# A change to a kernel

A Trainium2 kernel in raw Bass. Each change is traced through the code before it is run; then its result is given, and at the end why.

## The inputs

From the reference program:

~~~python
kernel_name = 'mk_xattn_ffn_d1_seqx_r8_6cf414'
~~~

The reference program's inputs, by name, type and shape:

~~~text
x: float32 [2, 512, 128]
ctx_1024: float32 [2, 77, 128]
L0_xattn_Wq: float32 [128, 128]
L0_xattn_bq: float32 [128]
L0_xattn_Wk: float32 [128, 128]
L0_xattn_bk: float32 [128]
L0_xattn_Wv: float32 [128, 128]
L0_xattn_bv: float32 [128]
L0_ffn_gate_w: float32 [128, 8]
L0_ffn_gate_b: float32 [8]
L0_ffn_w1: float32 [8, 128, 512]
L0_ffn_b1: float32 [8, 512]
L0_ffn_w2: float32 [8, 512, 128]
L0_ffn_b2: float32 [8, 128]
~~~

## The kernel

This version passes the check below. Parts that the changes do not touch are left out, as marked.

~~~python
from contextlib import ExitStack
import concourse.bass as bass
from concourse import mybir
F32 = mybir.dt.float32
BF16 = mybir.dt.bfloat16
F16 = mybir.dt.float16
U32 = mybir.dt.uint32
I32 = mybir.dt.int32
ALU = mybir.AluOpType
ACT = mybir.ActivationFunctionType
AX_X = mybir.AxisListType.X
P = 128
EPS = 1e-5
LOG_TINY = -87.33654
BIG = 4096.0
def xattn_moe_kernel(nc, x, ctx_in, Wq, bq, Wk, bk, Wv, bv, gate_w, gate_b, w1, b1, w2, b2, out):
    B, SQ, D = x.shape
    SKV = ctx_in.shape[1]
    E, _, H = w1.shape
    N = B * SQ
    I = SQ // P
    T = B * I
    S = E - 1
    J = S + T
    C = H // P
    SCALE = 1.0 / float(D) ** 0.5
    EXT = D + E
    ROW = EXT + 2
    RING = 8
    LOG_I, LOG_T, LOG_SQ = (n.bit_length() - 1 for n in (I, T, SQ))
    assert D == P and H == C * P and SKV <= P and B == 2 and E == 8 and T == S + 1
    assert (I, T, SQ) == (1 << LOG_I, 1 << LOG_T, 1 << LOG_SQ)
    rows_dram = nc.dram_tensor("token_rows", [N, ROW], F32).ap()
    with ExitStack() as ctx:
        def sb(name, shape, dt=F32):
            return ctx.enter_context(nc.sbuf_tensor(name, shape, dt))
        def sem(name):
            return ctx.enter_context(nc.semaphore(name))
        bank = [ctx.enter_context(nc.psum_tensor(f"bank{i}", [P, 512], F32)) for i in range(8)]
        x_sb = sb("x_sb", [P, B, I, EXT])
        ctx_sb = sb("ctx_sb", [SKV, B, D])
# ... lines 42 to 45 left out
        w1_sb = sb("w1_sb", [P, E, H])
        w2_sb = sb("w2_sb", [P, E, C, D])
        b1_sb, b1T = sb("b1_sb", [E * C, P]), sb("b1T", [P, E, C])
        w1_more = sb("w1_more", [P, T, H])
        ident = sb("ident", [P, P])
        centre = sb("centre", [P, P])
        before = sb("before", [P, P], BF16)
        ones_bf = sb("ones_bf", [P, P], BF16)
        half = sb("half", [P, I])
        slot_iota = sb("slot_iota", [P, T // 2, P, 2], F16)
        e_iota = sb("e_iota", [P, E])
        j_iota = sb("j_iota", [P, T])
        j_less_e = sb("j_less_e", [1, T, E])
        thr = sb("thr", [P, T])
        skip0 = sb("skip0", [1, T + 1, E], BF16)
        token = sb("token", [P, T])
        minus_e = sb("minus_e", [P, E + 1])
        warm = sb("warm", [1, 1])
        ctxT, wqT = sb("ctxT", [P, B, SKV]), sb("wqT", [P, P])
# ... lines 65 to 70 left out
        xn, xT = sb("xn", [P, B, I, D]), sb("xT", [P, B, I, P])
        p_sb, pn_sb = sb("p_sb", [P, B, I, SKV]), sb("pn_sb", [P, B, I, SKV])
        nsmax, ssum, sinv = (sb(n, [P, B, I]) for n in ("nsmax", "ssum", "sinv"))
        pT = sb("pT", [SKV, B, I, P])
        rows = sb("rows", [P, B, I, ROW])
        stats2, varp2, rstd2 = sb("stats2", [P, T, 6]), sb("varp2", [P, T]), sb("rstd2", [P, T])
        zr = sb("zr", [P, T, E])
        z, zd, ez = sb("z", [P, T, E]), sb("zd", [P, T, E]), sb("ez", [P, T, E])
        top, top_at = sb("top", [P, T, 8]), sb("top_at", [P, T, 8], U32)
        gap, second, pick = sb("gap", [P, T]), sb("second", [P, T]), sb("pick", [P, T])
        first_best, weight, weighted = (sb(n, [P, T]) for n in ("first_best", "weight", "weighted"))
        esum, inv_esum = sb("esum", [P, T]), sb("inv_esum", [P, T])
        r3, f3 = sb("r3", [P, T, E]), sb("f3", [P, T, E])
        chosen = sb("chosen", [P, T + 1, E], BF16)
        ntile, first = sb("ntile", [P, E + 1]), sb("first", [P, E + 1])
        cmp8, cmpj = sb("cmp8", [P, E, T]), sb("cmpj", [1, T, E])
        expert_f = sb("expert_f", [1, T])
        table = sb("table", [1, T + 1], I32)
        rtok, lo, hi = sb("rtok", [P, T], I32), sb("lo", [P, T], I32), sb("hi", [P, T], I32)
        ftok, tile_of = sb("ftok", [P, T]), sb("tile_of", [P, T])
        own_tile, from_own = sb("own_tile", [P, T]), sb("from_own", [P, T])
        moved = sb("moved", [P, T])
        chosen_token, chosen_first = sb("chosen_token", [P, T, S], F16), sb("chosen_first", [P, T], F16)
        rank16, lo16 = sb("rank16", [P, T], F16), sb("lo16", [P, T], F16)
        own_hot, home_hot, late_hot = (sb(n, [P, T // 2, P, 2], F16) for n in ("own_hot", "home_hot", "late_hot"))
# ... lines 96 to 121 left out
        pool_chain, dve_chain = sem("pool_chain"), sem("dve_chain")
# ... lines 123 to 133 left out
        xg_ready, x1_ready, zd_ready, ez_ready = (sem(n) for n in ("xg_ready", "x1_ready", "zd_ready", "ez_ready"))
        pick_ready, weight_ready, esum_ready = sem("pick_ready"), sem("weight_ready"), sem("esum_ready")
        top_ready, own_hot_ready, chosen_first_ready = sem("top_ready"), sem("own_hot_ready"), sem("chosen_first_ready")
        chosen_ready, rank_ps, chosen_token_ready, scale_ready, parts_ready = (sem(n) for n in (
            "chosen_ready", "rank_ps", "chosen_token_ready", "scale_ready", "parts_ready"))
        rows_stored = sem("rows_stored")
        own_ps, own_scale_ready, own_scale_ps = (sem(n) for n in ("own_ps", "own_scale_ready", "own_scale_ps"))
        hit_ready, late_ps = sem("hit_ready"), sem("late_ps")
        src_ready, dst_ready, table_ready = sem("src_ready"), sem("dst_ready"), sem("table_ready")
        late_src_ready = sem("late_src_ready")
        home_hot_ready, home_ps = sem("home_hot_ready"), sem("home_ps")
        neg_ident_ready, mean_parts_ready = sem("neg_ident_ready"), sem("mean_parts_ready")
        high_ready, high_gone, mid_ready, mid_gone, low_ready = (sem(n) for n in (
            "high_ready", "high_gone", "mid_ready", "mid_gone", "low_ready"))
        gathered = [sem(f"gathered{k}") for k in range(RING)]
        w1_copied = [sem(f"w1_copied{k}") for k in range(T)]
        late_stored = [sem(f"late_stored{j}") for j in range(T, J)]
        xs_ready, xsT_ps, xsT_ready, y_ps, y_ready, y_stored = (sem(n) for n in (
            "xs_ready", "xsT_ps", "xsT_ready", "y_ps", "y_ready", "y_stored"))
        xb2_ready = sem("xb2_ready")
        act_h_ps, act_h_ready, dve_h_ps, dve_h_ready = (sem(n) for n in (
            "act_h_ps", "act_h_ready", "dve_h_ps", "dve_h_ready"))
# ... lines 156 to 160 left out
        def s_tile(b, i, n=SKV + E):
            return s_bank[b][:, i * (SKV + E):i * (SKV + E) + n]
        def x1_tile(b, i):
            return bank[4 + 2 * b + i // 2][:, (i % 2) * EXT:(i % 2 + 1) * EXT]
        def expert_of(engine, j):
            return None if j < S else engine.value_load(table[0:1, j - S:j - S + 1], min_val=0, max_val=E - 1)
        def w1_of(j, c):
            return (w1_sb[:, j + 1] if j < S else w1_more[:, j - S])[:, c * P:(c + 1) * P]
        def w2_of(j, e, c):
            return w2_sb[:, j + 1, c, :] if j < S else w2_sb[:, bass.ds(e, 1), c, :].rearrange("p a d -> p (a d)")
        def b1_of(j, e, c):
            return b1T[:, j + 1, c:c + 1] if j < S else b1T[:, bass.ds(e, 1), c:c + 1].rearrange("p a c -> p (a c)")
        def b2_of(j, e):
            return b2_wide[:, j + 1, :] if j < S else b2_wide[:, bass.ds(e, 1), :].rearrange("p a d -> p (a d)")
        xsT_bank = [bank[6], bank[0]]
        act_h_bank, dve_h_bank = [bank[4], bank[2]], [bank[5], bank[3]]
        y_bank = [bank[7], bank[1]]
        HALF = C // 2
        def landed(j):
            return 16 * (j // RING + (1 if j % RING else 0))
        home_bank = bank[7][:, 0:D + 1]
        own_slot, own_slot_scale = bank[3][:, 0:S], bank[6][:, 0:3 * S].rearrange("p (k j) -> p k j", k=3)
        late_slot = bank[1][:, 0:5 * T].rearrange("p (k j) -> p k j", k=5)
        WARM_START, WARM_CTX, WARM_WQ, WARM_ROUTER, WARM_PART, WARM_RANK, WARM_HOME, WARM_TURN = 28, 9, 5, 24, 5, 22, 6, 5
        block = ctx.enter_context(nc.Block())
        @block.sync
        def _(sp):
            sp.dma_start(x_sb[:, 0, :, 0:D], x_dram[0]).then_inc(x_loaded[0], 16)
            sp.dma_start(x_sb[:, 1, :, 0:D], x_dram[1]).then_inc(x_loaded[1], 16)
            sp.dma_start(bk_sb[:, :], bk.rearrange("(d a) -> d a", a=1)).then_inc(bk_loaded, 16)
            sp.dma_start(bq_sb[:, :], bq.rearrange("(d a) -> d a", a=1)).then_inc(bq_loaded, 16)
            sp.dma_start(gw_sb[:, :], gate_w).then_inc(gw_loaded, 16)
            sp.dma_start(bv_col[:, :], bv.rearrange("(d a) -> d a", a=1)).then_inc(bv_col_loaded, 16)
            sp.dma_start(bv_wide[:, 0:D], bv.rearrange("(a d) -> a d", a=1).to_broadcast([SKV, D])).then_inc(bv_wide_loaded, 16)
            sp.dma_start(gb_sb[:, :], gate_b.rearrange("(a e) -> a e", a=1).to_broadcast([P, E])).then_inc(gate_loaded, 16)
            sp.dma_start(b1_sb[:, :], b1.rearrange("e (c q) -> (e c) q", q=P)).then_inc(b1_loaded, 16)
            for lo_e, hi_e in ((1, E // 2), (E // 2, E)):
                sp.dma_start(w1_sb[:, lo_e:hi_e], w1[lo_e:hi_e].rearrange("e d h -> d e h")).then_inc(experts_loaded, 16)
                for e in range(lo_e, hi_e):
                    sp.dma_start(w2_sb[:, e], w2[e].rearrange("(c p) d -> p c d", p=P)).then_inc(experts_loaded, 16)
            sp.dma_start(b2_wide[:, :, :], b2.rearrange("e d -> (e d)").rearrange("(a f) -> a f", a=1)
                         .to_broadcast([P, E * D])).then_inc(b2_loaded, 16)
            sp.wait_ge(rows_stored, 16 * B)
            sp.dma_start(w1_sb[:, 0], w1[0]).then_inc(expert0_loaded, 16)
            sp.dma_start(w2_sb[:, 0], w2[0].rearrange("(c p) d -> p c d", p=P)).then_inc(expert0_loaded, 16)
            sp.wait_ge(table_ready, 1)
            tiles = sp.value_load(table[0:1, T:T + 1], min_val=T, max_val=J)
            def copy_w1(k):
                e = sp.value_load(table[0:1, k:k + 1], min_val=0, max_val=E - 1)
                sp.dma_start(w1_more[:, k, :], w1_sb[:, bass.ds(e, 1), :].rearrange("p a h -> p (a h)")).then_inc(
                    w1_copied[k], 16)
            sp.wait_ge(experts_loaded, 16 * (2 + S))
            sp.wait_ge(expert0_loaded, 32)
            sp.wait_ge(gathered[1], 16)
            copy_w1(0)
            with ExitStack() as more:
                for j in range(T, J):
                    more.enter_context(sp.If(tiles > j))
                    copy_w1(j - S)
            sp.wait_ge(y_stored, 16 * T)
            with ExitStack() as more:
                for j in range(T, J):
                    more.enter_context(sp.If(tiles > j))
                    sp.wait_ge(late_stored[j - T], 16)
        @block.gpsimd
        def _(pool):
            made = [0]
            def step(ins):
                made[0] += 1
                ins.then_inc(pool_chain, 1)
            step(pool.memset(ident[:, :], 0.0))
            pool.memset(ones_bf[:, :], 1.0).then_inc(ones_bf_ready, 1)
            pool.wait_ge(pool_chain, 1)
            pool.affine_select(out=ident[:, :], in_=ident[:, :], compare_op=ALU.not_equal, fill=1.0, base=0,
                               pattern=[[-1, P]], channel_multiplier=1).then_inc(ident_ready, 1)
            step(pool.memset(centre[:, :], -1.0 / D))
            pool.wait_ge(pool_chain, made[0])
            pool.affine_select(out=centre[:, :], in_=centre[:, :], compare_op=ALU.not_equal, fill=1.0 - 1.0 / D, base=0,
                               pattern=[[-1, P]], channel_multiplier=1).then_inc(centre_ready, 1)
            pool.memset(neg_ident[:, :], 0.0).then_inc(neg_ident_ready, 1)
            pool.wait_ge(neg_ident_ready, 1)
            pool.affine_select(out=neg_ident[:, :], in_=neg_ident[:, :], compare_op=ALU.not_equal, fill=-1.0, base=0,
                               pattern=[[-1, P]], channel_multiplier=1).then_inc(neg_ident_ready, 1)
            pool.memset(bv_wide[:, D:], 0.0).then_inc(bv_pad_ready, 1)
            step(pool.memset(before[:, :], 1.0))
            step(pool.memset(half[:, :], -0.5))
            step(pool.memset(skip0[:, :, 1:], 0.0))
            step(pool.memset(skip0[:, :, 0:1], float(P)))
            pool.wait_ge(pool_chain, made[0])
            def inverse_root(src, dst, b, at):
                pool.wait_ge(var_ready, at)
                t = slice(b * I, (b + 1) * I)
                pool.tensor_tensor(dst[:, t], src[:, t], half[:, :], ALU.pow).then_inc(rstd_ready, 1)
            for b in range(B):
                inverse_root(varp, rstd, b, b + 1)
            pool.affine_select(out=before[:, :], in_=before[:, :], compare_op=ALU.is_gt, fill=0.0, base=0,
                               pattern=[[1, P]], channel_multiplier=-1)
            pool.memset(minus_e[:, :], -1.0)
            pool.memset(ntile[:, 0:1], 0.0)
            pool.memset(chosen[:, T, :], 0.0)
            for at, pattern, base, step_p in (
                    (slot_iota[:, :, :, :], [[0, T // 2], [1, P], [0, 2]], 0, 0), (e_iota[:, :], [[1, E]], 0, 0),
                    (j_iota[:, :], [[1, T]], S, 0), (j_less_e[:, :, :], [[1, T], [-1, E]], S - 1, 0), (thr[:, :], [[P, T]], P, 0),
                    (token[:, :].rearrange("p (b i) -> p b i", b=B), [[SQ, B], [1, I]], 1, I),
                    (token_part[:, :, 0].rearrange("p (b i) -> p b i", b=B), [[SQ, B], [0, I]], 0, I),
                    (token_part[:, :, 1].rearrange("p (b i) -> p b i", b=B), [[0, B], [1, I]], 1, 0)):
                last = pool.iota(at, pattern=pattern, base=base, channel_multiplier=step_p,
                                 allow_small_or_imprecise_dtypes=True)
            last.then_inc(consts_ready, 1)
            for b in range(B):
                inverse_root(varp2, rstd2, b, B + b + 1)
            def split(value, parts, spare):
                step(pool.tensor_copy(parts[:, :, 0], value))
                pool.wait_ge(pool_chain, made[0])
                step(pool.tensor_tensor(parts[:, :, 1], value, parts[:, :, 0], ALU.subtract))
                step(pool.tensor_tensor(spare[:, :], value, parts[:, :, 0], ALU.subtract))
                pool.wait_ge(pool_chain, made[0])
                return pool.tensor_tensor(parts[:, :, 2], spare[:, :], parts[:, :, 1], ALU.subtract)
            split(rows[:, :, :, EXT].rearrange("p b i -> p (b i)"), x_part[:, :, :, D], mean_rest).then_inc(mean_parts_ready, 1)
            pool.wait_ge(top_ready, T)
            pool.tensor_tensor(zd[:, :, :], top[:, :, :], top[:, :, 0].unsqueeze(2).to_broadcast([P, T, 8]),
                               ALU.subtract).then_inc(zd_ready, 1)
            pool.wait_ge(chosen_ready, 1)
            pool.tensor_tensor(chosen_token[:, :, :], chosen[:, 0:T, 1:], token[:, :].unsqueeze(2).to_broadcast([P, T, S]),
                               ALU.mult).then_inc(chosen_token_ready, 1)
            pool.wait_ge(weight_ready, 1)
            step(pool.tensor_tensor(weighted[:, :], weight[:, :], rstd2[:, :], ALU.mult))
            pool.wait_ge(pool_chain, made[0])
            pool.wait_ge(esum_ready, 1)
            pool.tensor_tensor(scale[:, :], weighted[:, :], inv_esum[:, :], ALU.mult).then_inc(scale_ready, 1)
            pool.wait_ge(scale_ready, 1)
            split(scale[:, :], scale_part, rest).then_inc(parts_ready, 1)
            def gather(j):
                pool.indirect_dma_start(gat[:, j, :], None, rows_dram,
                                        bass.IndirectOffsetOnAxis(src_row[:, j:j + 1], 0)).then_inc(gathered[j % RING], 16)
            def scatter(j):
                pool.wait_ge(y_ready, j + 1)
                pool.indirect_dma_start(out_dram, bass.IndirectOffsetOnAxis(dst_row[:, j:j + 1], 0), y_sb[:, j, :], None,
                                        bounds_check=N - 1, oob_is_err=False).then_inc(
                                            y_stored if j < T else late_stored[j - T], 16)
# ... lines 301 to 310 left out
            def gather_ahead(j):
                if landed(j) > 16:
                    pool.wait_ge(gathered[j % RING], landed(j) - 16)
                gather(j)
# ... lines 315 to 327 left out
        def _(act):
# ... lines 329 to 334 left out
            act.wait_ge(ctxT_ps, 1)
            act.copy(ctxT[:, :, :], bank[0][:, 0:B * SKV].rearrange("p (b s) -> p b s", b=B)).then_inc(ctxT_ready, 1)
            act.wait_ge(bq_loaded, 16)
            act.mul(bq_share[:, :], bq_sb[:, :], 1.0 / D).then_inc(bq_share_ready, 1)
# ... lines 339 to 345 left out
            def evict_pairs(b, to, banks, rows_n, done, ready):
                for h in range(I // 2):
                    act.wait_ge(done, 2 * b + h + 1)
                    act.copy(to[:, b, 2 * h:2 * h + 2], banks[b][h][0:rows_n, 0:2 * P]
                             .rearrange("p (i q) -> p i q", i=2)).then_inc(ready, 1)
            def evict_xT(b):
                for h in range(I // 2):
                    act.wait_ge(xT_ps, 2 * b + h + 1)
                    act.activation(xT[:, b, 2 * h:2 * h + 2], xT_bank[b][h][:, 0:2 * P].rearrange("p (i q) -> p i q", i=2),
                                   ACT.Identity, bias=1.0).then_inc(xT_ready, 1)
            act.wait_ge(sw_ps, 1)
            act.mul(score_w[:, :, 0:SKV], bank[3][:, 0:B * SKV].rearrange("p (b s) -> p b s", b=B), SCALE).then_inc(
                score_w_ready, 1)
            evict_xT(0)
            act.wait_ge(vT_ps, 1)
            act.wait_ge(bv_col_loaded, 16)
            act.activation(vT[:, :, :], bank[2][:, 0:B * SKV].rearrange("p (b s) -> p b s", b=B), ACT.Identity,
                           bias=bv_col[:, 0:1]).then_inc(vT_ready, 1)
            evict_xT(1)
            def exp_scores(b):
                act.wait_ge(max_ready, b + 1)
                act.wait_ge(xg_ready, b + 1)
                for i in range(I):
                    act.activation(p_sb[:, b, i], s_tile(b, i, SKV), ACT.Exp, bias=nsmax[:, b, i:i + 1],
                                   accum_out=ssum[:, b, i:i + 1]).then_inc(p_ready, 1)
            exp_scores(0)
            exp_scores(1)
            evict_pairs(0, pT, pT_bank, SKV, pT_ps, pT_ready)
            evict_pairs(1, pT, pT_bank, SKV, pT_ps, pT_ready)
            for k in range(2 * B):
                act.wait_ge(stats_ready, k + 1)
                act.copy(rows[:, k // 2, k % 2 * 2:k % 2 * 2 + 2, 0:EXT],
                         bank[4 + k][:, 0:2 * EXT].rearrange("p (i d) -> p i d", i=2)).then_inc(x1_ready, 1)
            for b in range(B):
                act.wait_ge(x1_ready, 2 * (b + 1))
                act.wait_ge(var_ready, B + b + 1)
                act.dma_start(rows_store[b], rows[:, b].rearrange("p i c -> p (i c)")).then_inc(rows_stored, 16)
            def keep_part(k, part):
                return act.copy(x_part[:, 2 * k:2 * k + 2, part, 0:D],
                                bank[4 + k][:, 0:2 * EXT].rearrange("p (i d) -> p i d", i=2)[:, :, 0:D])
            for k in range(2 * B):
                keep_part(k, 0).then_inc(high_ready, 1)
            for k in range(2 * B):
                act.wait_ge(high_gone, k + 1)
                keep_part(k, 1).then_inc(mid_ready, 1)
            act.wait_ge(zd_ready, 1)
            act.activation(ez[:, :, :], zd[:, :, :], ACT.Exp).then_inc(ez_ready, 1)
            for k in range(2 * B):
                act.wait_ge(mid_gone, k + 1)
                keep_part(k, 2).then_inc(low_ready, 1)
            def copy_xsT(j):
                act.wait_ge(xsT_ps, j + 1)
                act.copy(xsT[:, j % 2], xsT_bank[j % 2][:, 0:P]).then_inc(xsT_ready, 1)
            def relu_half(j):
                e = expert_of(act, j)
                act.wait_ge(act_h_ps, j + 1)
                for c in range(HALF):
                    act.activation(hT[:, j % 2, c], act_h_bank[j % 2][:, c * P:(c + 1) * P], ACT.Relu,
                                   bias=b1_of(j, e, c)).then_inc(act_h_ready, 1)
            def step_and_next(j):
                if j == 0:
                    relu_half(0)
                    copy_xsT(1)
                elif j + 1 < T:
                    copy_xsT(j + 1)
                    relu_half(j)
                elif j + 1 < J:
                    with act.If(tiles <= j + 1):
                        relu_half(j)
                    with act.Else():
                        copy_xsT(j + 1)
                        relu_half(j)
                        step_and_next(j + 1)
                else:
                    relu_half(j)
# ... lines 421 to 427 left out
        def _(dve):
            made = [0]
            def step(ins):
                made[0] += 1
                ins.then_inc(dve_chain, 1)
                return made[0]
            def settled(at=None):
                dve.wait_ge(dve_chain, made[0] if at is None else at)
            def over_e(a, n=E):
                return a.unsqueeze(2).to_broadcast([a.shape[0], a.shape[1], n])
            def over_t(a, n=T):
                return a.unsqueeze(1).to_broadcast([a.shape[0], n, a.shape[1]])
            def over_slots(a):
                return a[:, :].rearrange("p (h u) -> p h u", u=2).unsqueeze(2).to_broadcast([P, T // 2, P, 2])
            def variance(src, b, stats, mv, varp):
# ... lines 443 to 450 left out
            def normalize(t):
                dve.tensor_scalar(xn[:, t // I, t % I], x_sb[:, t // I, t % I, 0:D], mv[:, t, 0:1], rstd[:, t:t + 1],
                                  ALU.subtract, ALU.mult).then_inc(xn_ready, 1)
# ... lines 454 to 473 left out
            def softmax(b):
                dve.wait_ge(p_ready, I * (b + 1))
                step(dve.reciprocal(sinv[:, b], ssum[:, b]))
                settled()
                dve.tensor_tensor(pn_sb[:, b], p_sb[:, b], over_e(sinv[:, b], SKV), ALU.mult).then_inc(pn_ready, 1)
# ... lines 479 to 488 left out
            def first_stats(k):
                t = 2 * k
                dve.wait_ge(x1_ps, k + 1)
                dve.bn_stats(stats2[:, t, :], x1_tile(t // I, t % I)[:, 0:D])
            def second_stats(k):
                t = 2 * k + 1
                dve.bn_stats(stats2[:, t, :], x1_tile(t // I, t % I)[:, 0:D]).then_inc(stats_ready, 1)
            def pair_mean(k):
                dve.wait_ge(stats_ready, k + 1)
                for t in (2 * k, 2 * k + 1):
                    at = step(dve.bn_aggr(rows[:, t // I, t % I, EXT:], stats2[:, t, :]))
                return at
            def batch_variance(b, means_at):
                settled(means_at)
                ts = slice(b * I, (b + 1) * I)
                dve.tensor_scalar(varp2[:, ts], rows[:, b, :, EXT + 1], EPS, None, ALU.add).then_inc(var_ready, 1)
            for k in range(2):
                first_stats(k)
# ... lines 507 to 517 left out
            def normalized_logits(b):
                dve.wait_ge(x1_ready, 2 * (b + 1))
                dve.wait_ge(rstd_ready, B + b + 1)
                ts = slice(b * I, (b + 1) * I)
                return step(dve.tensor_tensor(zr[:, ts, :], rows[:, b, :, D:EXT], over_e(rstd2[:, ts], E), ALU.mult))
            def logits(b, zr_at):
                ts = slice(b * I, (b + 1) * I)
                settled(zr_at)
                return step(dve.tensor_tensor(z[:, ts, :], zr[:, ts, :], over_t(gb_sb[:, :], I), ALU.add))
            def best_of(b, z_at):
                settled(z_at)
                for t in range(b * I, (b + 1) * I):
                    dve.max(top[:, t, :], z[:, t, :]).then_inc(top_ready, 1)
            def indices(t):
                dve.wait_ge(top_ready, t + 1)
                return step(dve.max_index(top_at[:, t, :], top[:, t, :], z[:, t, :]))
# ... lines 534 to 536 left out
            for t in range(I - 2):
                indices(t)
            zr_at = normalized_logits(1)
            indices(I - 2)
            z_at = logits(1, zr_at)
            indices(I - 1)
            best_of(1, z_at)
            for t in range(I, T):
                indices(t)
            step(dve.tensor_tensor(gap[:, :], top[:, :, 1], top[:, :, 0], ALU.subtract))
            settled()
            step(dve.scalar_tensor_tensor(out=second[:, :], in0=gap[:, :], scalar=LOG_TINY, in1=top_at[:, :, 1],
                                          op0=ALU.is_gt, op1=ALU.mult))
            settled()
            dve.tensor_tensor(pick[:, :], second[:, :], top_at[:, :, 0], ALU.max).then_inc(pick_ready, 1)
            dve.wait_ge(pick_ready, 1)
            dve.tensor_tensor(chosen[:, 0:T, :], over_t(e_iota[:, :]), over_e(pick[:, :]),
                              ALU.is_equal).then_inc(chosen_ready, 1)
            dve.tensor_scalar(chosen_first[:, :], pick[:, :], 1.0, None, ALU.is_equal).then_inc(chosen_first_ready, 1)
            first_at = step(dve.tensor_tensor(first_best[:, :], second[:, :], top_at[:, :, 0], ALU.is_le))
            dve.wait_ge(ez_ready, 1)
            esum_at = step(dve.tensor_reduce(esum[:, :], ez[:, :, :], AX_X, ALU.add))
            settled(first_at)
            dve.tensor_tensor(weight[:, :], first_best[:, :], ez[:, :, 1], ALU.max).then_inc(weight_ready, 1)
            settled(esum_at)
            dve.reciprocal(inv_esum[:, :], esum[:, :]).then_inc(esum_ready, 1)
            rank = bank[2][:, 0:(T + 1) * E].rearrange("p (t e) -> p t e", e=E)
            dve.wait_ge(rank_ps, 1)
            step(dve.tensor_tensor(r3[:, :, :], rank[:, 0:T, :], chosen[:, 0:T, :], ALU.mult))
            settled()
            with nc.allow_low_precision("ranks are whole numbers below 2**11"):
                rank_at = step(dve.tensor_reduce(rank16[:, :], r3[:, :, :], AX_X, ALU.add))
            settled(rank_at)
            dve.tensor_tensor(own_hot[:, :, :, :], slot_iota[:, :, :, :], over_slots(rank16), ALU.is_equal).then_inc(own_hot_ready, 1)
            dve.wait_ge(own_hot_ready, 1)
            dve.wait_ge(chosen_first_ready, 1)
            dve.tensor_tensor(home_hot[:, :, :, :], own_hot[:, :, :, :], over_slots(chosen_first), ALU.mult).then_inc(home_hot_ready, 1)
            dve.wait_ge(own_ps, 1)
            dve.tensor_scalar(src_row[:, 0:S], own_slot, -1.0, 0.0, ALU.add, ALU.max).then_inc(src_ready, 1)
            dve.wait_ge(parts_ready, 1)
            dve.tensor_tensor(own_scale[:, :, :, :], chosen[:, 0:T, 1:].unsqueeze(2).to_broadcast([P, T, 3, S]),
                              scale_part[:, :, :].unsqueeze(3).to_broadcast([P, T, 3, S]), ALU.mult).then_inc(own_scale_ready, 1)
            rtok_at = step(dve.tensor_copy(rtok[:, :], rank16[:, :]))
            own_tile_at = step(dve.tensor_scalar(own_tile[:, :], pick[:, :], -1.0, None, ALU.add))
            settled(rtok_at)
            hi_at = step(dve.tensor_single_scalar(hi[:, :], rtok[:, :], P.bit_length() - 1, ALU.arith_shift_right))
            empty_at = step(dve.tensor_scalar(empty[:, 0:S], own_slot, 0.0, BIG, ALU.is_equal, ALU.mult))
            cmp_at = step(dve.tensor_tensor(cmp8[:, :, :], over_e(rank[:, T, :], T), over_t(thr[:, :], E), ALU.is_gt))
            settled(empty_at)
            step(dve.scalar_tensor_tensor(out=dst_row[:, 0:S], in0=own_slot, scalar=-1.0, in1=empty[:, 0:S],
                                          op0=ALU.add, op1=ALU.add))
            settled(cmp_at)
# ... lines 589 to 604 left out
            def home_rows():
                dve.wait_ge(home_ps, 1)
                settled(own_sum_at)
                dve.tensor_scalar(xs[:, 0], home_bank[:, 0:D], home_bank[:, D:D + 1], slot_scale[:, 0:1], ALU.subtract,
                                  ALU.mult).then_inc(xs_ready, 1)
            def late_hot_rows():
                settled(moved_at)
                tile_at = step(dve.tensor_tensor(tile_of[:, :], from_own[:, :], moved[:, :], ALU.add))
                dve.tensor_tensor(late_hot[:, :, :, :], slot_iota[:, :, :, :], over_slots(lo16), ALU.is_equal)
                settled(tile_at)
                return step(dve.tensor_tensor(hit[:, :, :], over_e(tile_of[:, :], T), over_t(j_iota[:, :]), ALU.is_equal))
            def late_hits(hit_at):
                settled(hit_at)
                dve.tensor_tensor(hit_part[:, :, :, :], hit[:, :, :].unsqueeze(2).to_broadcast([P, T, 5, T]),
                                  token_part[:, :, :].unsqueeze(3).to_broadcast([P, T, 5, T]), ALU.mult).then_inc(hit_ready, 1)
            def late_rows():
                dve.wait_ge(late_ps, 1)
                row_at = step(dve.tensor_reduce(late_row[:, :], late_slot[:, 0:2].rearrange("p k j -> p j k"), AX_X, ALU.add))
                step(dve.tensor_reduce(slot_scale[:, S:], late_slot[:, 2:].rearrange("p k j -> p j k"), AX_X,
                                       ALU.add))
                settled(row_at)
                dve.tensor_scalar(src_row[:, S:], late_row[:, :], -1.0, 0.0, ALU.add, ALU.max).then_inc(late_src_ready, 1)
            def late_goals():
                empty_at = step(dve.tensor_scalar(empty[:, S:], late_row[:, :], 0.0, BIG, ALU.is_equal, ALU.mult))
                settled(empty_at)
                dve.scalar_tensor_tensor(out=dst_row[:, S:], in0=late_row[:, :], scalar=-1.0, in1=empty[:, S:],
                                         op0=ALU.add, op1=ALU.add).then_inc(dst_ready, 1)
            def late_table():
                step(dve.tensor_tensor(cmpj[:, :, :], over_t(first[0:1, 1:]), j_less_e[:, :, :], ALU.is_le))
                tiles_at = step(dve.tensor_scalar(table[:, T:T + 1], first[0:1, E:E + 1], float(E), None, ALU.add))
                settled(tiles_at - 1)
                expert_at = step(dve.tensor_reduce(expert_f[:, :], cmpj[:, :, :], AX_X, ALU.add))
                settled(expert_at)
                dve.tensor_scalar(table[:, 0:T], expert_f[:, :], float(E - 1), None, ALU.min).then_inc(table_ready, 1)
            def scale_rows(j):
                dve.wait_ge(gathered[j % RING], landed(j))
                dve.tensor_scalar(xs[:, j % 2], gat[:, j, 0:D], gat[:, j, EXT:EXT + 1], slot_scale[:, j:j + 1], ALU.subtract,
                                  ALU.mult).then_inc(xs_ready, 1)
            def relu_half(j):
                e = expert_of(dve, j)
                dve.wait_ge(dve_h_ps, j + 1)
                for c in range(HALF, C):
                    dve.tensor_scalar(hT[:, j % 2, c], dve_h_bank[j % 2][:, (c - HALF) * P:(c - HALF + 1) * P],
                                      b1_of(j, e, c), 0.0, ALU.add, ALU.max).then_inc(dve_h_ready, 1)
            def add_b2(j):
                e = expert_of(dve, j)
                if j >= 2:
                    dve.wait_ge(y_ready, j - 1)
                dve.tensor_tensor(xb2[:, j % 2], home_bank[:, 0:D] if j == 0 else gat[:, j, 0:D], b2_of(j, e), ALU.add).then_inc(xb2_ready, 1)
            def add_residual(j):
                dve.wait_ge(xb2_ready, j + 1)
                dve.wait_ge(y_ps, j + 1)
                dve.tensor_tensor(y_sb[:, j, :], y_bank[j % 2][:, 0:D], xb2[:, j % 2], ALU.add).then_inc(y_ready, 1)
            def step_and_next(j):
                if j == 0:
                    relu_half(0)
                    scale_rows(1)
                    late_hits(hit_at)
                elif j == 1:
                    scale_rows(2)
                    late_rows()
                    dve.wait_ge(xsT_ps, 2)
                    relu_half(1)
                    scale_rows(3)
                    late_goals()
                    late_table()
                elif j == 2:
                    relu_half(2)
                    add_b2(1)
                    add_residual(0)
                elif j + 1 < T:
                    scale_rows(j + 1)
                    add_b2(j - 1)
                    add_residual(j - 2)
                    relu_half(j)
                elif j + 1 < J:
                    with dve.If(tiles <= j + 1):
                        finish(j)
                    with dve.Else():
                        scale_rows(j + 1)
                        add_b2(j - 1)
                        add_residual(j - 2)
                        relu_half(j)
                        step_and_next(j + 1)
                else:
                    finish(j)
            def finish(j):
                add_b2(j - 1)
                add_residual(j - 2)
                relu_half(j)
                add_b2(j)
                add_residual(j - 1)
                add_residual(j)
            dve.wait_ge(b2_loaded, 16)
            home_rows()
            add_b2(0)
            hit_at = late_hot_rows()
            for j in range(S):
                step_and_next(j)
            dve.wait_ge(table_ready, 1)
            tiles = dve.value_load(table[0:1, T:T + 1], min_val=T, max_val=J)
            step_and_next(S)
        @block.tensor
        def _(pe):
            def keep_warm(n, to):
                for _ in range(n):
                    pe.matmul(to[:, 0:P], ones_bf[:, :], ones_bf[:, :], start=True, stop=True)
# ... lines 712 to 721 left out
            ctxT_all = ctxT[:, :, :].rearrange("p b s -> p (b s)")
            pe.matmul(bank[2][:, 0:B * SKV], wk_sb[:, :], ctxT_all, start=True, stop=True).then_inc(kT_ps, 1)
            pe.wait_ge(centre_ready, 1)
            pe.wait_ge(wq_loaded, 16)
            pe.matmul(bank[1][:, 0:P], wq_sb[:, :], centre[:, :], start=True, stop=True).then_inc(wqT_ps, 1)
            keep_warm(WARM_WQ, bank[7])
            pe.wait_ge(gw_loaded, 16)
            pe.matmul(bank[4][:, 0:E], centre[:, :], gw_sb[:, :], start=True, stop=True).then_inc(gwc_ps, 1)
            pe.wait_ge(kT_ready, 1)
            pe.wait_ge(wqT_ready, 1)
            pe.matmul(bank[3][:, 0:B * SKV], wqT[:, :], kT[:, :, :].rearrange("p b s -> p (b s)"),
                      start=True, stop=True).then_inc(sw_ps, 1)
            def transpose_pair(b, h):
                for i in (2 * h, 2 * h + 1):
                    pe.wait_ge(xn_ready, b * I + i + 1)
                    ins = pe.transpose(xT_bank[b][h][:, i % 2 * P:(i % 2 + 1) * P], xn[:, b, i], ident[:, :])
                ins.then_inc(xT_ps, 1)
# ... lines 739 to 745 left out
            def values(b):
                pe.matmul(v_bank[0:SKV, b * EXT:b * EXT + D], ctxT[:, b, :], wv_sb[:, :], start=True, stop=True)
            transpose_pair(0, 0)
            pe.wait_ge(wv_loaded, 16)
            pe.matmul(bank[2][:, 0:B * SKV], wv_sb[:, :], ctxT_all, start=True, stop=True).then_inc(vT_ps, 1)
            transpose_pair(0, 1)
            pe.wait_ge(gwc_ready, 1)
# ... lines 753 to 773 left out
            def add_x(b):
                pe.wait_ge(xg_ready, b + 1)
                for i in range(I):
                    pe.matmul(x1_tile(b, i), ident[:, :], x_sb[:, b, i, :], start=i % 2 == 0, stop=False,
                              skip_group_check=True)
            def attend_pair(b, h):
                pe.wait_ge(pT_ready, 2 * b + h + 1)
                for i in (2 * h, 2 * h + 1):
                    ins = pe.matmul(x1_tile(b, i), pT[:, b, i], v_sb[:, b], start=False, stop=True, skip_group_check=True)
                ins.then_inc(x1_ps, 1)
# ... lines 784 to 792 left out
            keep_warm(WARM_ROUTER, bank[2])
            def take_off(k, part):
                pe.matmul(bank[4 + k][:, 0:2 * EXT].rearrange("p (i d) -> p i d", i=2)[:, :, 0:D], neg_ident[:, :],
                          x_part[:, 2 * k:2 * k + 2, part, 0:D], start=False, stop=True, skip_group_check=True).then_inc(
                              high_gone if part == 0 else mid_gone, 1)
            pe.wait_ge(neg_ident_ready, 2)
# ... lines 799 to 814 left out
                          start=False, stop=False, skip_group_check=True)
            pe.matmul(rank, before[:, :], chosen[:, :, :].rearrange("p t e -> p (t e)"), start=False, stop=True,
                      skip_group_check=True).then_inc(rank_ps, 1)
            keep_warm(WARM_RANK, bank[0])
            pe.wait_ge(own_hot_ready, 1)
            pe.wait_ge(chosen_token_ready, 1)
            for t in range(T):
                ins = pe.matmul(own_slot, own_hot[:, t // 2, :, t % 2], chosen_token[:, t], start=t == 0, stop=t == T - 1)
            ins.then_inc(own_ps, 1)
            pe.wait_ge(home_hot_ready, 1)
            pe.wait_ge(mean_parts_ready, 1)
            pe.wait_ge(low_ready, 2 * B)
            def bring_home(part):
                for t in part:
                    for k in range(3):
                        ins = pe.matmul(home_bank, home_hot[:, t // 2, :, t % 2], x_part[:, t, k, :],
                                        start=t == 0 and k == 0, stop=t == T - 1 and k == 2)
                return ins
            bring_home(range(T // 2))
            pe.wait_ge(own_scale_ready, 1)
            for t in range(T):
                ins = pe.matmul(own_slot_scale.rearrange("p k j -> p (k j)"), own_hot[:, t // 2, :, t % 2],
                                own_scale[:, t].rearrange("p k j -> p (k j)"), start=t == 0, stop=t == T - 1)
            ins.then_inc(own_scale_ps, 1)
            bring_home(range(T // 2, T)).then_inc(home_ps, 1)
            keep_warm(WARM_HOME, bank[0])
            def turn_x(j):
                pe.wait_ge(xs_ready, j + 1)
                pe.transpose(xsT_bank[j % 2][:, 0:P], xs[:, j % 2], ident[:, :]).then_inc(xsT_ps, 1)
            def layer1(j):
                if j >= S:
                    pe.wait_ge(w1_copied[j - S], 16)
                pe.wait_ge(xsT_ready, j + 1)
                for c in range(C):
                    to, at, done = ((act_h_bank, c, act_h_ps) if c < HALF else (dve_h_bank, c - HALF, dve_h_ps))
                    ins = pe.matmul(to[j % 2][:, at * P:(at + 1) * P], w1_of(j, c), xsT[:, j % 2], start=True, stop=True)
                    if c in (HALF - 1, C - 1):
                        ins.then_inc(done, 1)
            def late_slots():
                pe.wait_ge(hit_ready, 1)
                for t in range(T):
                    ins = pe.matmul(late_slot.rearrange("p k j -> p (k j)"), late_hot[:, t // 2, :, t % 2],
                                    hit_part[:, t].rearrange("p k j -> p (k j)"), start=t == 0, stop=t == T - 1)
                ins.then_inc(late_ps, 1)
            def layer2(j):
                e = expert_of(pe, j)
                if j == S:
                    pe.wait_ge(expert0_loaded, 32)
                if j == 0:
                    pe.wait_ge(xb2_ready, 1)
                elif j == 1:
                    pe.wait_ge(late_src_ready, 1)
                else:
                    pe.wait_ge(y_ready, j - 1)
                for c in range(C):
                    if c < HALF:
                        pe.wait_ge(act_h_ready, HALF * j + c + 1)
                    else:
                        pe.wait_ge(dve_h_ready, (C - HALF) * j + c - HALF + 1)
                    ins = pe.matmul(y_bank[j % 2][:, 0:D], hT[:, j % 2, c], w2_of(j, e, c), start=c == 0, stop=c == C - 1)
                    if j == 0 and c == HALF - 1:
                        turn_x(1)
                ins.then_inc(y_ps, 1)
            def step_and_next(j):
                if j == 0:
                    turn_x(0)
                    keep_warm(WARM_TURN, bank[0])
                    layer1(0)
                    layer2(0)
                elif j == 1:
                    late_slots()
                    layer1(1)
                    turn_x(2)
                elif j + 1 < T:
                    layer1(j)
                    turn_x(j + 1)
                    layer2(j - 1)
                elif j + 1 < J:
                    layer1(j)
                    with pe.If(tiles <= j + 1):
                        layer2(j - 1)
                        layer2(j)
                    with pe.Else():
                        turn_x(j + 1)
                        layer2(j - 1)
                        step_and_next(j + 1)
                else:
                    layer1(j)
                    layer2(j - 1)
                    layer2(j)
# ... lines 905 to 910 left out
_INS = ['x', 'ctx_1024', 'L0_xattn_Wq', 'L0_xattn_bq', 'L0_xattn_Wk', 'L0_xattn_bk', 'L0_xattn_Wv', 'L0_xattn_bv',
        'L0_ffn_gate_w', 'L0_ffn_gate_b', 'L0_ffn_w1', 'L0_ffn_b1', 'L0_ffn_w2', 'L0_ffn_b2']
def kernel(**inputs):
# ... lines 914 to 919 left out
    for name in _INS:
        a = _np.ascontiguousarray(inputs[name])
        arrays[f"in_{name}"] = a
        args.append(nc.dram_tensor(f"in_{name}", a.shape, _mybir.dt.from_np(a.dtype), kind="ExternalInput").ap())
    shape = inputs['x'].shape
    args.append(nc.dram_tensor("out_0", shape, _mybir.dt.float32, kind="ExternalOutput").ap())
# ... lines 926 to 929 left out
~~~

## The check

Each version is built for the chip and then run in the instruction-level simulator with its race detector on. The run must end, and the outputs must be finite and agree with the reference within bounds. A version can fail by a data race, a semaphore race, a deadlock, NaN or inf, wrong values, a read of memory that it has not written, or a refusal by the build. The simulator fills memory that was never written with NaN and refuses most reads of bytes that still belong to an earlier tile.

## Change 1, to the kernel above

~~~diff
--- before.py
+++ after.py
@@ -27,8 +27,10 @@
     EXT = D + E
     ROW = EXT + 2
     RING = 8
+    FAR = 2048
     LOG_I, LOG_T, LOG_SQ = (n.bit_length() - 1 for n in (I, T, SQ))
     assert D == P and H == C * P and SKV <= P and B == 2 and E == 8 and T == S + 1
+    assert N + P < FAR
     assert (I, T, SQ) == (1 << LOG_I, 1 << LOG_T, 1 << LOG_SQ)
     rows_dram = nc.dram_tensor("token_rows", [N, ROW], F32).ap()
     with ExitStack() as ctx:
@@ -52,7 +54,7 @@
         before = sb("before", [P, P], BF16)
         ones_bf = sb("ones_bf", [P, P], BF16)
         half = sb("half", [P, I])
-        slot_iota = sb("slot_iota", [P, T // 2, P, 2], F16)
+        lo_iota, slot_iota = sb("lo_iota", [P, P], F16), sb("slot_iota", [P, T // 2, P, 2], F16)
         e_iota = sb("e_iota", [P, E])
         j_iota = sb("j_iota", [P, T])
         j_less_e = sb("j_less_e", [1, T, E])
@@ -77,10 +79,10 @@
         zr = sb("zr", [P, T, E])
         z, zd, ez = sb("z", [P, T, E]), sb("zd", [P, T, E]), sb("ez", [P, T, E])
         top, top_at = sb("top", [P, T, 8]), sb("top_at", [P, T, 8], U32)
-        gap, second, pick = sb("gap", [P, T]), sb("second", [P, T]), sb("pick", [P, T])
+        second, pick = sb("second", [P, T]), sb("pick", [P, T])
         first_best, weight, weighted = (sb(n, [P, T]) for n in ("first_best", "weight", "weighted"))
         esum, inv_esum = sb("esum", [P, T]), sb("inv_esum", [P, T])
-        r3, f3 = sb("r3", [P, T, E]), sb("f3", [P, T, E])
+        f3 = sb("f3", [P, T, E])
         chosen = sb("chosen", [P, T + 1, E], BF16)
         ntile, first = sb("ntile", [P, E + 1]), sb("first", [P, E + 1])
         cmp8, cmpj = sb("cmp8", [P, E, T]), sb("cmpj", [1, T, E])
@@ -143,6 +145,7 @@
         late_src_ready = sem("late_src_ready")
         home_hot_ready, home_ps = sem("home_hot_ready"), sem("home_ps")
         neg_ident_ready, mean_parts_ready = sem("neg_ident_ready"), sem("mean_parts_ready")
+        lo_iota_ready, slot_iota_ready = sem("lo_iota_ready"), sem("slot_iota_ready")
         high_ready, high_gone, mid_ready, mid_gone, low_ready = (sem(n) for n in (
             "high_ready", "high_gone", "mid_ready", "mid_gone", "low_ready"))
         gathered = [sem(f"gathered{k}") for k in range(RING)]
@@ -181,7 +184,7 @@
         home_bank = bank[7][:, 0:D + 1]
         own_slot, own_slot_scale = bank[3][:, 0:S], bank[6][:, 0:3 * S].rearrange("p (k j) -> p k j", k=3)
         late_slot = bank[1][:, 0:5 * T].rearrange("p (k j) -> p k j", k=5)
-        WARM_START, WARM_CTX, WARM_WQ, WARM_ROUTER, WARM_PART, WARM_RANK, WARM_HOME, WARM_TURN = 28, 9, 5, 24, 5, 22, 6, 5
+        WARM_START, WARM_CTX, WARM_WQ, WARM_ROUTER, WARM_PART, WARM_RANK, WARM_HOME, WARM_TURN = 28, 9, 5, 40, 3, 17, 10, 5
         block = ctx.enter_context(nc.Block())
         @block.sync
         def _(sp):
@@ -253,13 +256,18 @@
                 pool.tensor_tensor(dst[:, t], src[:, t], half[:, :], ALU.pow).then_inc(rstd_ready, 1)
             for b in range(B):
                 inverse_root(varp, rstd, b, b + 1)
-            pool.affine_select(out=before[:, :], in_=before[:, :], compare_op=ALU.is_gt, fill=0.0, base=0,
+            pool.iota(lo_iota[:, :], pattern=[[1, P]], base=-FAR, channel_multiplier=0,
+                      allow_small_or_imprecise_dtypes=True).then_inc(lo_iota_ready, 1)
+            step(pool.affine_select(out=before[:, :], in_=before[:, :], compare_op=ALU.is_gt, fill=0.0, base=0,
+                                    pattern=[[1, P]], channel_multiplier=-1))
+            pool.wait_ge(pool_chain, made[0])
+            pool.affine_select(out=before[:, :], in_=before[:, :], compare_op=ALU.not_equal, fill=-float(FAR), base=0,
                                pattern=[[1, P]], channel_multiplier=-1)
             pool.memset(minus_e[:, :], -1.0)
             pool.memset(ntile[:, 0:1], 0.0)
             pool.memset(chosen[:, T, :], 0.0)
             for at, pattern, base, step_p in (
-                    (slot_iota[:, :, :, :], [[0, T // 2], [1, P], [0, 2]], 0, 0), (e_iota[:, :], [[1, E]], 0, 0),
+                    (e_iota[:, :], [[1, E]], 0, 0),
                     (j_iota[:, :], [[1, T]], S, 0), (j_less_e[:, :, :], [[1, T], [-1, E]], S - 1, 0), (thr[:, :], [[P, T]], P, 0),
                     (token[:, :].rearrange("p (b i) -> p b i", b=B), [[SQ, B], [1, I]], 1, I),
                     (token_part[:, :, 0].rearrange("p (b i) -> p b i", b=B), [[SQ, B], [0, I]], 0, I),
@@ -361,6 +369,12 @@
             act.wait_ge(bv_col_loaded, 16)
             act.activation(vT[:, :, :], bank[2][:, 0:B * SKV].rearrange("p (b s) -> p b s", b=B), ACT.Identity,
                            bias=bv_col[:, 0:1]).then_inc(vT_ready, 1)
+            def spread_slots(h):
+                act.wait_ge(lo_iota_ready, 1)
+                at = slice(h * T // 4, (h + 1) * T // 4)
+                act.copy(slot_iota[:, at, :, :], lo_iota[:, :].unsqueeze(1).unsqueeze(3).to_broadcast([P, T // 4, P, 2])).then_inc(
+                    slot_iota_ready, 1)
+            spread_slots(0)
             evict_xT(1)
             def exp_scores(b):
                 act.wait_ge(max_ready, b + 1)
@@ -371,6 +385,7 @@
             exp_scores(0)
             exp_scores(1)
             evict_pairs(0, pT, pT_bank, SKV, pT_ps, pT_ready)
+            spread_slots(1)
             evict_pairs(1, pT, pT_bank, SKV, pT_ps, pT_ready)
             for k in range(2 * B):
                 act.wait_ge(stats_ready, k + 1)
@@ -543,9 +558,9 @@
             best_of(1, z_at)
             for t in range(I, T):
                 indices(t)
-            step(dve.tensor_tensor(gap[:, :], top[:, :, 1], top[:, :, 0], ALU.subtract))
             settled()
-            step(dve.scalar_tensor_tensor(out=second[:, :], in0=gap[:, :], scalar=LOG_TINY, in1=top_at[:, :, 1],
+            dve.wait_ge(zd_ready, 1)
+            step(dve.scalar_tensor_tensor(out=second[:, :], in0=zd[:, :, 1], scalar=LOG_TINY, in1=top_at[:, :, 1],
                                           op0=ALU.is_gt, op1=ALU.mult))
             settled()
             dve.tensor_tensor(pick[:, :], second[:, :], top_at[:, :, 0], ALU.max).then_inc(pick_ready, 1)
@@ -562,21 +577,25 @@
             dve.reciprocal(inv_esum[:, :], esum[:, :]).then_inc(esum_ready, 1)
             rank = bank[2][:, 0:(T + 1) * E].rearrange("p (t e) -> p t e", e=E)
             dve.wait_ge(rank_ps, 1)
-            step(dve.tensor_tensor(r3[:, :, :], rank[:, 0:T, :], chosen[:, 0:T, :], ALU.mult))
-            settled()
             with nc.allow_low_precision("ranks are whole numbers below 2**11"):
-                rank_at = step(dve.tensor_reduce(rank16[:, :], r3[:, :, :], AX_X, ALU.add))
+                rank_at = step(dve.tensor_reduce(rank16[:, :], rank[:, 0:T, :], AX_X, ALU.min))
+            dve.wait_ge(slot_iota_ready, 2)
             settled(rank_at)
             dve.tensor_tensor(own_hot[:, :, :, :], slot_iota[:, :, :, :], over_slots(rank16), ALU.is_equal).then_inc(own_hot_ready, 1)
             dve.wait_ge(own_hot_ready, 1)
             dve.wait_ge(chosen_first_ready, 1)
-            dve.tensor_tensor(home_hot[:, :, :, :], own_hot[:, :, :, :], over_slots(chosen_first), ALU.mult).then_inc(home_hot_ready, 1)
+            def home_hots(half):
+                at = slice(half * T // 4, (half + 1) * T // 4)
+                dve.tensor_tensor(home_hot[:, at], own_hot[:, at], chosen_first[:, half * T // 2:(half + 1) * T // 2].rearrange(
+                    "p (h u) -> p h u", u=2).unsqueeze(2).to_broadcast([P, T // 4, P, 2]), ALU.mult).then_inc(home_hot_ready, 1)
+            home_hots(0)
             dve.wait_ge(own_ps, 1)
             dve.tensor_scalar(src_row[:, 0:S], own_slot, -1.0, 0.0, ALU.add, ALU.max).then_inc(src_ready, 1)
+            home_hots(1)
             dve.wait_ge(parts_ready, 1)
             dve.tensor_tensor(own_scale[:, :, :, :], chosen[:, 0:T, 1:].unsqueeze(2).to_broadcast([P, T, 3, S]),
                               scale_part[:, :, :].unsqueeze(3).to_broadcast([P, T, 3, S]), ALU.mult).then_inc(own_scale_ready, 1)
-            rtok_at = step(dve.tensor_copy(rtok[:, :], rank16[:, :]))
+            rtok_at = step(dve.tensor_scalar(rtok[:, :], rank16[:, :], float(FAR), None, ALU.add))
             own_tile_at = step(dve.tensor_scalar(own_tile[:, :], pick[:, :], -1.0, None, ALU.add))
             settled(rtok_at)
             hi_at = step(dve.tensor_single_scalar(hi[:, :], rtok[:, :], P.bit_length() - 1, ALU.arith_shift_right))
@@ -659,15 +678,14 @@
                 if j == 0:
                     relu_half(0)
                     scale_rows(1)
-                    late_hits(hit_at)
                 elif j == 1:
                     scale_rows(2)
                     late_rows()
                     dve.wait_ge(xsT_ps, 2)
                     relu_half(1)
                     scale_rows(3)
+                    late_table()
                     late_goals()
-                    late_table()
                 elif j == 2:
                     relu_half(2)
                     add_b2(1)
@@ -698,7 +716,7 @@
             dve.wait_ge(b2_loaded, 16)
             home_rows()
             add_b2(0)
-            hit_at = late_hot_rows()
+            late_hits(late_hot_rows())
             for j in range(S):
                 step_and_next(j)
             dve.wait_ge(table_ready, 1)
@@ -821,22 +839,22 @@
             for t in range(T):
                 ins = pe.matmul(own_slot, own_hot[:, t // 2, :, t % 2], chosen_token[:, t], start=t == 0, stop=t == T - 1)
             ins.then_inc(own_ps, 1)
-            pe.wait_ge(home_hot_ready, 1)
             pe.wait_ge(mean_parts_ready, 1)
-            pe.wait_ge(low_ready, 2 * B)
-            def bring_home(part):
-                for t in part:
+            def bring_home(half):
+                pe.wait_ge(home_hot_ready, half + 1)
+                pe.wait_ge(low_ready, B * (half + 1))
+                for t in range(half * T // 2, (half + 1) * T // 2):
                     for k in range(3):
                         ins = pe.matmul(home_bank, home_hot[:, t // 2, :, t % 2], x_part[:, t, k, :],
                                         start=t == 0 and k == 0, stop=t == T - 1 and k == 2)
                 return ins
-            bring_home(range(T // 2))
+            bring_home(0)
             pe.wait_ge(own_scale_ready, 1)
             for t in range(T):
                 ins = pe.matmul(own_slot_scale.rearrange("p k j -> p (k j)"), own_hot[:, t // 2, :, t % 2],
                                 own_scale[:, t].rearrange("p k j -> p (k j)"), start=t == 0, stop=t == T - 1)
             ins.then_inc(own_scale_ps, 1)
-            bring_home(range(T // 2, T)).then_inc(home_ps, 1)
+            bring_home(1).then_inc(home_ps, 1)
             keep_warm(WARM_HOME, bank[0])
             def turn_x(j):
                 pe.wait_ge(xs_ready, j + 1)
@@ -850,6 +868,8 @@
                     ins = pe.matmul(to[j % 2][:, at * P:(at + 1) * P], w1_of(j, c), xsT[:, j % 2], start=True, stop=True)
                     if c in (HALF - 1, C - 1):
                         ins.then_inc(done, 1)
+                    if j == 1 and c == HALF - 1:
+                        turn_x(2)
             def late_slots():
                 pe.wait_ge(hit_ready, 1)
                 for t in range(T):
@@ -880,11 +900,10 @@
                     turn_x(0)
                     keep_warm(WARM_TURN, bank[0])
                     layer1(0)
+                    late_slots()
                     layer2(0)
                 elif j == 1:
-                    late_slots()
                     layer1(1)
-                    turn_x(2)
                 elif j + 1 < T:
                     layer1(j)
                     turn_x(j + 1)
~~~

### Trace

1. Hunks in order.
 - `FAR = 2048` and `assert N + P < FAR`: constants.
 - New `lo_iota` [P,P] F16; `gap` and `r3` removed.
 - New semaphores `lo_iota_ready`, `slot_iota_ready`.
 - Warm counts: `keep_warm` matmuls only.
 - Pool: iota into `lo_iota`, a second affine_select on `before`, the `slot_iota` iota dropped.
 - ACT: `spread_slots(0)` and `(1)` write `slot_iota`.
 - DVE: `second` reads `zd`; `rank16` becomes a min over `rank` (bank 2); `home_hot` made in halves; `rtok` adds FAR; `late_table` before `late_goals`; `late_hits` earlier.
 - PE: `bring_home(half)` with split waits on `home_hot_ready` and `low_ready`, writing bank 7; `turn_x(2)` inside `layer1(1)`; `late_slots` before `layer2(0)`.

2. Sizes. E = 8, S = 7, T = 8, B = 2, so I = T/B = 4, SQ = 512, N = 1024. N + P = 1152 is below 2048, so the assertion holds.

3. `before`. The first select keeps 1.0 where i - p > 0, else 0. The second, with `not_equal`, fills -2048 where i = p. `pool.wait_ge(pool_chain, made[0])` stands between the two in-place passes. -2048 is a power of two, exact in BF16. The matmul `pe.matmul(rank, before[:, :], chosen[...])` therefore adds -2048 to the chosen expert's entry. Row T has `chosen[:, T, :]` = 0, so the totals in `rank[:, T, :]` used by `cmp8` do not move.

4. `rank16`. The chosen entry lies between -2048 and about -896; the other entries are counts of at least 0. The min takes the chosen one. F16 holds whole numbers up to 2048 in magnitude exactly. One PSUM input for a VectorE reduce is legal. The low-precision context still encloses it. This closes.

5. `slot_iota`. Pool writes `lo_iota` = -2048 .. -1921 and raises `lo_iota_ready` to 1. `spread_slots(0)` covers slots 0:2, `spread_slots(1)` covers 2:4, each as [P,2,P,2]; together they fill [P,4,P,2]. DVE has `dve.wait_ge(slot_iota_ready, 2)` before `own_hot`. Rank r matches slot r for r < 128. ACT waiting on Pool makes no cycle: the iota waits only on the first variances, which DVE forms without `slot_iota`.

6. `late_hot`. It compares the shifted `slot_iota` with `lo16`. Is `lo16` shifted too? The lines that write `lo16` are left out, and `rtok` is now back at the unshifted rank. If `lo16` comes from `rtok` it would be 0 .. 127 and never match; if it comes from `rank16` it would match. This stays open and is not used for the verdict.

7. `zd` for `gap`. `zd[:, :, 1]` is top[1] - top[0], the same value as `gap`. Pool writes it after `top_ready` reaches T, and DVE has `dve.wait_ge(zd_ready, 1)` after issuing every `dve.max`. The preceding `settled()` covers `top_at`. Closed.

8. `home_hot` halves. `home_hots(0)` takes `at` = 0:2 with `chosen_first` columns 0:4 as [P,2,1→P,2]; `home_hots(1)` takes 2:4 with columns 4:8. `home_hot_ready` becomes 1, then 2, and PE waits for `half + 1`. Tiles t = 0..3 use t // 2 = 0, 1. The counts agree.

9. `low_ready`. It is raised by
 `keep_part(k, 2).then_inc(low_ready, 1)` for k = 0, 1, 2, 3, on ACT. `keep_part` reads `bank[4 + k][:, 0:2 * EXT]` and writes `x_part[:, 2*k:2*k+2, part, 0:D]`. The old wait was `pe.wait_ge(low_ready, 2 * B)` = 4, before any home matmul. The new one is `pe.wait_ge(low_ready, B * (half + 1))`: 2 for half 0, 4 for half 1.

10. As data for the moving operand, 2 is enough in half 0: k = 0 and 1 wrote `x_part` tiles 0..3, exactly the tiles read. The old 4, however, guarded the output as well. Where does half 0 write? `home_bank = bank[7][:, 0:D + 1]`, and the first matmul, t = 0 and k = 0, has start=True. At `low_ready` = 2 ACT has finished banks 4 and 5; `keep_part(2, 2)` on bank 6 and `keep_part(3, 2)` on bank 7 remain. The latter reads columns 0:272 of bank 7, of which the home matmul overwrites 0:129. Does some other wait order `keep_part(3, 2)` before `bring_home(0)`?

11. Waits ahead of `bring_home(0)` on PE:
 - `own_hot_ready`: DVE, after `rank_ps` and `slot_iota_ready` = 2, which ACT raises before any `keep_part`.
 - `chosen_token_ready`: Pool, after `chosen_ready` from DVE.
 - `mean_parts_ready`: Pool, from the means and `x_part[..., D]`, no `low_ready`.
 - `home_hot_ready` ≥ 1: DVE. The DVE path passes `ez_ready`, raised by ACT before the loop of `keep_part(k, 2)`.
 None of these follows `keep_part(3, 2)`. The omitted PE lines before `rank_ps` issue the take-offs, whose `mid_gone` the last parts wait for; a wait there for `low_ready` = 4 would make the old and new waits needless, and the printed code places them here.

12. So the PE write to bank 7 and ACT's read of bank 7 have no order between them. The Trainium skill's PSUM page says two engines on one bank and quadrant at once is a collision, reads against writes included, and that nothing in the chip arbitrates it. Even without overlap, the third part of tiles 6 and 7 could be read after the overwrite.

13. Bank 6 has the same weakness. `own_slot_scale` is in bank 6 and its matmuls wait for `own_scale_ready`, which comes through `parts_ready`, `esum_ready` and `weight_ready`. The last ACT event behind these is `ez_ready`, before `keep_part(2, 2)`. Formerly the `low_ready` wait of 4 stood ahead of these matmuls; now only 2 does.

14. `late_slots` writes bank 1 before `layer2(0)`; `hit_ready` is raised by DVE before `step_and_next(0)`, needing `home_ps` but no later PE work, so there is no cycle. The first `y_bank[1]` write still waits for `late_src_ready`, after `late_rows` read bank 1 with `settled(row_at)`; the scale reduce precedes that instruction on DVE's queue.

15. `turn_x(2)` inside `layer1(1)` waits for `xs_ready` = 3, raised by `scale_rows(2)`, which DVE issues before `late_rows` and `relu_half(1)`; `late_ps` does not depend on it. Bank 6 was copied out at `xsT_ready` ≥ 1, and `layer1(1)` waits for 2. In the swap, `late_table` reads `first` and `late_goals` reads `late_row`; neither needs the other. Both close.

16. Weighing. The unordered pair on bank 7, with its companion on bank 6, follows from printed lines and exists on every schedule, since no wait covers it. The open question on `lo16` would show only in late output rows, at the end. A race detector would be expected to stop first at the home matmul into bank 7 against ACT's third part copy.

Verdict before the run: it fails with a data race (chance of passing: 4 in 100).

### Result

The version failed with a data race.

~~~text
PsumBankConflict: PSUM bank conflict (core 0): PE WRITE(bank7) and the earlier Activation READ(bank7) both use PSUM bank 7, partitions 0-31, and nothing orders them: the earlier instruction is Activation instruction #48 and engine PE is only synchronized with Activation instructions through #46.
Prior Instruction I-615 : ACT TensorCopy wait:S[mid_gone]>=4 out=[dt.bfloat16@x_part_set+2580:[[3096, 128], [387, 2], [1, 128]]] in=[dt.float32@bank7_set:[[512, 128], [136, 2], [1, 128]]]  update:S[low_ready]++1
Current Instruction I-2486 :  PE Matmult wait:S[low_ready]>=2 out=[dt.float32@bank7_set:[[512, 128], [1, 129]]] in=[dt.bfloat16@x_part_set:[[3096, 128], [1, 129]], dt.float16@home_hot_set:[[1024, 128], [2, 128]]] start_tensor_calc=True stop_tensor_calc=False tile_size=(128, 128) tile_position=(0, 0) 
~~~

## Trying a fix

Steps 10 to 12 found it: PE stands at `low_ready` 2, Activation instruction #46, while the bank 7 read is #48, whose increment makes `low_ready` 4. `bring_home(0)` must wait for `2 * B`; that also covers step 13's bank 6, and both `home_hot` halves stay.

~~~diff
--- before.py
+++ after.py
@@ -843,5 +843,5 @@
             def bring_home(half):
                 pe.wait_ge(home_hot_ready, half + 1)
-                pe.wait_ge(low_ready, B * (half + 1))
+                pe.wait_ge(low_ready, 2 * B)
                 for t in range(half * T // 2, (half + 1) * T // 2):
                     for k in range(3):
~~~

A count of 4 is reached only after `keep_part(3, 2)` has read bank 7, and `keep_part(2, 2)` bank 6. The wait precedes both PE writes. The PE work that ACT's last parts need, the take-offs included, is issued earlier on PE, so no cycle appears. The remaining risk is step 6: if the left-out lines form `lo16` from the unshifted `rtok`, `late_hot` never matches the shifted `slot_iota`, and late rows would be wrong. Chance of passing: 77 in 100.

The patched version passed the check.

The run confirms that a wait for 4 in both halves orders the bank 7 read before the first home matmul, though the patched version was not run on a chip. The patch cures the fault and keeps the `home_hot` halves. It gives up the start of half 0 at count 2. That the take-offs come earlier on PE rests on left-out lines; the pass shows that no deadlock follows.

## Why change 1 failed

The rule: accesses by two engines to one PSUM bank and quadrant must be ordered, reads included and whatever the columns. A matmul that reuses a bank as its output must therefore come after the last read by another engine, through a wait of its own or through other waits, beside the order that its input data needs. Before the change `pe.wait_ge(low_ready, 2 * B)` did both.

The race detector enforces it, and the Trainium skill's PSUM page is its source. Where the two overlap in time, a chip raises the collision error and the read mostly returns wrong data; where the matmul merely finishes first, the third part of tile 6 is taken from overwritten data (neither was run).

The trace in hindsight. The verdict before the run was right. Steps 9 to 12 decided it: the count 2 was matched to the tiles read, then tested against the bank written. Step 10 has one false detail, "reads columns 0:272 of bank 7": after `[:, :, 0:D]` the read is columns 0:128 and 136:264. Step 9 leaves out the same slice where it says that `keep_part` reads `bank[4 + k][:, 0:2 * EXT]`. The 129-column write still covers the first run. Step 12's "tiles 6 and 7" is too wide for the same reason: the first run is tile 6, while tile 7 is read from columns 136:264, which the home matmul does not write, so without overlap only tile 6 could be read after the overwrite.

Step 13's second race, `own_slot_scale` in bank 6 against `keep_part(2, 2)`, stands in the code but was not reported. The patched version lacks it, since the wait for 4 precedes those matmuls.

Step 6 rested on left-out lines. The patched version differs only in the wait and its outputs agree, so `lo16` fits the shifted `slot_iota` on the check's inputs. Step 11's doubt about left-out PE lines is settled by "only synchronized with Activation instructions through #46".

To carry over. When a wait on a shared counter is split so that each half waits only for its own input, check what the full count also guarded, above all whether a later increment marks the last read of the PSUM bank about to be overwritten.
